# A change to a kernel

A Trainium2 kernel in raw Bass. Each change is traced through the code before it is run; then its result is given, and at the end why.

## The inputs

The reference program's inputs, by name, type and shape:

~~~text
x: float32 [32, 128, 128]
cond_1024: float32 [32, 128]
L0_cond_W: float32 [128, 256]
L0_cond_b: float32 [128]
L0_cond_alpha: float32 [128]
L0_attn_Wq: float32 [128, 128]
L0_attn_bq: float32 [128]
L0_attn_Wk: float32 [128, 128]
L0_attn_bk: float32 [128]
L0_attn_Wv: float32 [128, 128]
L0_attn_bv: float32 [128]
L0_attn_Wo: float32 [128, 128]
L0_attn_bo: float32 [128]
L0_attn_rel_k_emb: float32 [257, 8]
L0_attn_rel_v_emb: float32 [257, 8]
L0_cond2_Wx: float32 [128, 128]
L0_cond2_Wh: float32 [128, 128]
L0_cond2_b: float32 [128]
L0_ffn_router_w: float32 [8, 128]
L0_ffn_expert_w1: float32 [8, 512, 128]
L0_ffn_expert_b1: float32 [8, 512]
L0_ffn_expert_w2: float32 [8, 128, 512]
L0_ffn_expert_b2: float32 [8, 128]
~~~

## The kernel

This version passes the check below. Parts that the changes do not touch are left out, as marked.

~~~python
from contextlib import ExitStack
import concourse.bass as bass
from concourse import mybir
F32 = mybir.dt.float32
U32 = mybir.dt.uint32
I32 = mybir.dt.int32
ALU = mybir.AluOpType
ACT = mybir.ActivationFunctionType
AX = mybir.AxisListType
P = 128
B = 32
T = 128
D = 128
H = 16
DH = D // H
QUAD = 4
NHG = H // QUAD
BANK = 512
E = 8
FF = 512
FC = FF // P
TC = BANK // B
NCH = T // TC
JT = BANK // P
GB = 4
NG = B // GB
N = B * T
NT = N // P
CAP = N + P
NS = 71
NULL = NS - 2 * N // P
MT = NT + 1
REL = 2 * T - 1
LOWEST = -3.0e38
def build(nc, a):
    with ExitStack() as ctx:
        def sb(name, shape, dt=F32):
            return ctx.enter_context(nc.sbuf_tensor(name, shape, dt))
        def sem(name):
            return ctx.enter_context(nc.semaphore(name))
        s2_dram = nc.dram_tensor("s2_scratch", (H * B, T, T), F32).ap()
        ident = sb("ident", [P, P])
        q_all = sb("q_all", [P, B, T])
        wz, wh = sb("wz", [P, D]), sb("wh", [P, D])
        wq, wk, wv, wo = (sb(n, [P, D]) for n in ("wq", "wk", "wv", "wo"))
        wx2, wh2 = sb("wx2", [P, D]), sb("wh2", [P, D])
        cols = sb("cols", [P, 6])
        bv_bc = sb("bv_bc", [P, D])
        leak = sb("leak", [P, 1])
        hs = sb("hs", [P, T, B])
        k_all = sb("k_all", [P, B, T])
        wod, wf = sb("wod", [P, D]), sb("wf", [P, D])
        bias2 = sb("bias2", [P, 1])
        hc = sb("hc", [P, B])
        OT = q_all[:].rearrange("p b t -> p (b t)").rearrange("p (t b) -> p t b", b=B)
        xT = k_all[:].rearrange("p b t -> p (b t)").rearrange("p (t b) -> p t b", b=B)
        TOT = hs[:].rearrange("p t b -> p (t b)").rearrange("p (b h d) -> p b h d", h=H, d=DH)
# ... lines 58 to 64 stand in the diff
        V9 = sba("V9", [P, B, H, DH + 1])
        relv = sba("relv", [P, T, DH])
        scan = ctx.enter_context(ExitStack())
        def sbs(name, shape, dt=F32):
            return scan.enter_context(nc.sbuf_tensor(name, shape, dt))
        xT1 = sbs("xT1", [P, T, B])
        h0 = sbs("h0", [P, B])
        xz = [sbs(f"xz{i}", [P, TC, B, 2]) for i in range(2)]
        gl = sbs("gl", [P, B, 2])
        pre = sbs("pre", [P, B, 2])
        mask = sbs("mask", [P, QUAD])
        RK = sbs("RK", [P, REL])
        QD = [sbs(f"QD{i}", [P, QUAD, QUAD, B]) for i in range(3)]
        SETS = 4
        stage = [sbs(f"s2stage{i}", [P, NHG, QUAD, T]) for i in range(SETS)]
        banks = ctx.enter_context(nc.psum_tensor("banks", [P, 8 * BANK], F32))
        ps = [banks[:, i * BANK:(i + 1) * BANK] for i in range(8)]
# ... lines 82 to 99 left out
        s_kz = sem("key_blocks_cleared")
        s_kb = [sem(f"key_blocks_loaded{i}") for i in range(2)]
# ... lines 102 to 118 left out
        def load_keys(sp, g):
            for h in range(QUAD):
                sp.dma_start(KB[g % 2][h::QUAD, h], k_all[h::QUAD, 4 * g:4 * g + 4, :]).then_inc(s_kb[g % 2], 16)
        s2_in = s2_dram.rearrange("(h p r) q k -> q h p r k", h=H, r=2)
        def load_relative(sp, U):
            b, half = U // 2, U % 2
            src = s2_in[:, b % H:b % H + 1, half * HH:(half + 1) * HH, b // H:b // H + 1, :]
            sp.dma_start(s2t[U % RING][:], src.rearrange("q a p r k -> q (a p r) k")).then_inc(s_s2l[U % RING], 16)
        def values(pe, g, bank):
            for j in range(4):
                mm = pe.matmul(ps[bank][:, j * D:(j + 1) * D], hs[:, :, 4 * g + j], wv[:], start=True, stop=True)
            mm.then_inc(s_vps, 1)
        def copy_values(dve, g, bank):
            dve.wait_ge(s_vps, g + 1)
            dve.tensor_tensor(V9[:, 4 * g:4 * g + 4, :, 0:DH], ps[bank][:].rearrange("p (b h d) -> p b h d", b=4, d=DH),
                              bv_bc[:].rearrange("p (h d) -> p h d", d=DH).unsqueeze(1).broadcast_to([P, 4, H, DH]),
                              ALU.add).then_inc(s_vf, 1)
        def quad(G):
            return slice(QUAD * G, QUAD * G + QUAD)
        with nc.Block() as block:
            @block.sync
            def _(sp):
                for dst, src in ((wz[:], a["wz"]), (wh[:], a["wh"]), (h0[:], a["condT"]), (cols[:], a["cols"])):
                    sp.dma_start(dst, src).then_inc(s_scan_in, 16)
                sp.dma_start(xT1[:, 0:TC, :], a["xT"][:, 0:TC, :]).then_inc(s_x[0], 16)
                sp.dma_start(xz[0][:], a["xz"][:, 0:TC]).then_inc(s_xz[0], 16)
# ... lines 145 to 147 left out
                sp.dma_start(xT1[:, TC:, :], a["xT"][:, TC:, :]).then_inc(s_x[1], 16)
                sp.dma_start(xz[1][:], a["xz"][:, TC:2 * TC]).then_inc(s_xz[1], 16)
# ... lines 150 to 154 left out
                for G in range(NQ):
                    m = (G + 1) // QUAD
                    if (G + 1) % QUAD == 0 and 1 <= m < NCH - 1:
                        sp.wait_ge(s_pre, m * TC)
# ... lines 159 to 171 left out
            def _(pe):
                pe.wait_ge(s_scan_in, 16 * 4)
                def column_products(bank, lo, hi, w, moving, first, last):
                    for c in range(QUAD):
                        at = slice(32 * c, 32 * c + 32)
                        mm = pe.matmul(ps[bank][at, lo:hi], w[:, at], moving, start=first, stop=last,
                                       tile_position=(0, 32 * c), skip_group_check=True)
                    return mm
                def project(w, bank, G):
                    return column_products(bank, 0, QUAD * B, w, hs[:, quad(G), :], True, True)
                def input_sums(G):
                    if G == 0 or G == QUAD:
                        pe.wait_ge(s_x[G // QUAD], 16)
# ... lines 185 to 211 left out
                for t in range(T):
# ... lines 213 to 216 left out
                    column_products(SG % 2, k * B, (k + 1) * B, wh, state(t - 1), False, True).then_inc(s_gpre, 1)
# ... lines 218 to 234 left out
                for g in range(VG // 2):
# ... lines 236 to 240 left out
                    if g == 0:
                        pe.wait_ge(s_qf, NQ)
                        pe.matmul(ps[2][:, 0:D], wod[:], wx2[:], start=True, stop=True)
                        pe.matmul(ps[2][:, D:D + 1], wx2[:], cols[:, 4:5], start=True, stop=True).then_inc(s_wf, 1)
            @block.scalar
            def _(act):
# ... lines 247 to 255 left out
                for t in range(T):
# ... lines 257 to 261 left out
                    act.activation(hs[:, t, :], pre[:, :, 1], ACT.Tanh).then_inc(s_h, 1)
# ... lines 263 to 278 left out
                act.wait_ge(s_kz, 2)
# ... lines 280 to 283 left out
            def _(dve):
                dve.wait_ge(s_scan_in, 16 * 4)
                dve.tensor_scalar(leak[:], cols[:, 1:2], -1.0, 1.0, ALU.mult, ALU.add).then_inc(s_leak, 1)
                def copy_queries(G):
                    sums = ps[2][:, 0:QUAD * B].rearrange("p (t b) -> p t b", b=B)
                    dve.wait_ge(s_qps, G + 1)
                    dve.tensor_scalar(q_all[:, :, quad(G)].rearrange("p b t -> p t b"), sums, cols[:, 2:3], None,
                                      ALU.add).then_inc(s_qf, 1)
                def copy_scores(G, x):
# ... lines 293 to 296 left out
                    lo, hi = parts[x]
                    dve.tensor_copy(stage[G % SETS][:, lo:hi].rearrange("p g q k -> p (g q k)"),
                                    banks[:, (4 + lo) * BANK:(4 + hi) * BANK]).then_inc(s_s2c, 1)
                for t in range(T):
                    SG, k = t // QUAD, t % QUAD
                    G = SG - 2
                    if t % TC == 0:
                        dve.wait_ge(s_xz[t // TC % 2], 16 * (t // TC // 2 + 1))
                    dve.wait_ge(s_gate, t + 1)
                    dve.tensor_tensor_scan(pre[:].rearrange("p b x -> p (b x)"),
                                           xz[t // TC % 2][:, t % TC].rearrange("p b x -> p (b x)"),
                                           gl[:].rearrange("p b x -> p (b x)"), 0.0, ALU.mult, ALU.add)\
# ... lines 309 to 319 left out
                for h in (2, 3):
                    op = dve.tensor_scalar(QD[(NQ - 1) % 3][:, :, h, :],
                                           q_all[:, :, quad(NQ - 1)].rearrange("p b t -> p t b"),
                                           mask[:, h:h + 1], None, ALU.mult)
                op.then_inc(s_qe, 1)
                for G in (NQ - 2, NQ - 1):
                    dve.wait_ge(s_s2, G + 1)
                    dve.wait_ge(s_s2w[G % SETS], 16 * (G // SETS))
                    dve.tensor_copy(stage[G % SETS][:, 0:2].rearrange("p g q k -> p (g q k)"),
                                    banks[:, 4 * BANK:6 * BANK]).then_inc(s_s2e, 1)
# ... lines 330 to 332 left out
                dve.wait_ge(s_wf, 1)
                dve.tensor_copy(wf[:], ps[2][:, 0:D])
                dve.tensor_tensor(bias2[:], ps[2][:, D:D + 1], cols[:, 5:6], ALU.add).then_inc(s_wfc, 1)
            @block.gpsimd
# ... lines 337 to 343 stand in the diff
                    if G >= 3:
                        pool.wait_ge(s_s2, G - 2)
                    for h in range(QUAD if G < NQ - 1 else 2):
                        t = QUAD * (G + 1) + 1 + h // 2
                        if h % 2 == 0 and t < T:
                            pool.wait_ge(s_pre, t + 1)
                        op = pool.tensor_scalar(QD[G % 3][:, :, h, :], q_all[:, :, quad(G)].rearrange("p b t -> p t b"),
                                                mask[:, h:h + 1], None, ALU.mult)
# ... lines 352 to 355 left out
        def column_products(pe, bank, lo, hi, w, moving, first=True, last=True):
            for c in range(QUAD):
                at = slice(32 * c, 32 * c + 32)
                mm = pe.matmul(ps[bank][at, lo:hi], w[:, at], moving, start=first, stop=last,
# ... lines 360 to 367 stand in the diff
            UG = 2 * GB
            NU = NG * UG
            LEAD = 3
            PAIRS = B // 2
            QL = 32
            QJ = T // QL
            JOBS = 4
            JOB_AT = (1, 2, 3, 4)
            PIECE_AT = (5, 6, 8, 9)
# ... lines 377 to 382 stand in the diff
            w1e = sb4("w1e", [P, BANK])
            w2e = sb4("w2e", [P, GBH, QL])
# ... lines 385 to 390 stand in the diff
            s_sub = sem("maxima_subtracted")
            s_tr = sem("scores_transposed")
            s_exp = sem("numerators_ready")
            s_zero = sem("product_bank_cleared")
            s_w1 = sem("value_products_ready")
# ... lines 396 to 402 stand in the diff
            s_w2t = sem("relative_value_products_turned")
            s_w2n = sem("relative_value_products_normalised")
            s_tot = sem("totals_cleared")
            s_acc1 = sem("value_products_added")
            s_acc2 = sem("relative_value_products_added")
# ... lines 408 to 413 stand in the diff
                return 0 if g < 1 else 2 * (min(g, NG) - 1) + (sum(x % 2 == odd and x < s for x in JOB_AT) if g < NG else 0)
            def bank6_jobs(S):
                return max(0, (S - 1) // 2) + relative_jobs(S, 1)
            def w1_copied(b):
                return bank6_jobs(2 * b + 2) + 1
            def pieces_before(S):
                return sum(UG * (g + 1) + x < S for g in range(NG - 1)
                           for x in (PIECE_AT if g < NG - 2 else LAST_PIECE_AT))
            with nc.Block() as block:
                @block.sync
                def _(sp):
                    for U in range(RING // 2, NU):
                        if U >= RING:
                            sp.wait_ge(s_add, U - RING + 1)
                        load_relative(sp, U)
# ... lines 429 to 438 stand in the diff
                        pool.wait_ge(s_add, U + 1)
                        pool.tensor_tensor(sc[U % RING][:], sc[U % RING][:],
                                           mx[U % RING][:].unsqueeze(2).broadcast_to([P, HH, T]), ALU.subtract)\
                            .then_inc(s_sub, 1)
                    def add_value(b):
                        if b == 0:
                            pool.wait_ge(s_tot, 2)
# ... lines 446 to 461 stand in the diff
                    for U in range(LEAD):
                        shift(U)
                    for S in range(NU + 3):
                        if S + LEAD < NU:
# ... lines 466 to 468 left out
                        if S in (2, 3):
                            clear(S - 2)
                        if S >= 4 and S % 2 == 0:
# ... lines 472 to 479 stand in the diff
                        g = b // GB
                        if b % GB == 0:
                            pe.wait_ge(s_kb[g % 2], (g // 2 + 1) * (16 * QUAD))
                        if b:
                            pe.wait_ge(s_add, 2 * b)
                        for j in range(QUAD):
                            mm = pe.matmul(ps[j][:], q_all[32 * j:32 * j + 32, b, :],
                                           KB[g % 2][32 * j:32 * j + 32, :, b % GB, :], start=True, stop=True,
                                           tile_position=(32 * j, 0))
                            if j % 2:
                                mm.then_inc(s_s1, 1)
                    def turn_scores(U):
                        pe.wait_ge(s_sub, U + 1)
                        for x in range(2):
                            if U:
                                pe.wait_ge(s_exp, 2 * U - 1 + x)
                            blocked = ps[4 + x][:].rearrange("p (a q h x) -> p a h q x", a=2, h=2, x=2)
                            for j in range(4):
                                mm = pe.transpose(blocked[:, j // 2, j % 2], sc[U % RING][:, 4 * x + j, :], ident[:])
                            mm.then_inc(s_tr, 1)
                    def value_product(b):
                        S = 2 * b + 2
                        if b % GB == 0:
                            pe.wait_ge(s_vf, b // GB + 1)
                        if b == 0:
                            pe.wait_ge(s_zero, 1)
                        else:
                            pe.wait_ge(s_e6, bank6_jobs(S))
                        pe.wait_ge(s_exp, 2 * S)
                        for h in range(H):
                            i, j = h // QJ, h % QJ
                            bh = b % GB * H + h
                            mm = pe.matmul(ps[6][32 * j:32 * j + DH + 1, i * T:(i + 1) * T], V9[:, b, h, :],
                                           PT[b // GB % 2][:, bh // 2, 0:T // 2, bh % 2, :], start=True, stop=True,
                                           tile_position=(0, 32 * j))
                        mm.then_inc(s_w1, 1)
                    def relative_product(g, k, bank):
                        for ql in range(k * QPJ, (k + 1) * QPJ):
                            for j in range(QJ):
                                q = QL * j + ql
                                mm = pe.matmul(ps[bank][32 * j:32 * j + DH, ql % QPJ * GBH:(ql % QPJ + 1) * GBH],
                                               relv[:, T - 1 - q, :], PT[g % 2][:, :, q // 2, :, q % 2],
                                               start=True, stop=True, tile_position=(0, 32 * j))
                        mm.then_inc(s_w2, 1)
                    def turn_values(b):
                        pe.wait_ge(s_e6, w1_copied(b))
                        if b == 0:
                            pe.wait_ge(s_vf, VG)
                        else:
                            pe.wait_ge(s_wn, b)
# ... lines 530 to 534 left out
                    values(pe, VG // 2, 7)
                    content_scores(1)
                    for S in range(NU + 1):
                        g, s = S // UG, S % UG
                        if (S + LEAD) % 2 == 0 and S + LEAD < NU:
                            content_scores((S + LEAD) // 2)
                        if S < NU:
                            turn_scores(S)
                        if S + 1 < VG // 2:
                            pe.wait_ge(s_vf, VG // 2 + S + 1)
                            values(pe, VG // 2 + 1 + S, 7)
# ... lines 546 to 549 left out
                        if 1 <= g < NG and s in JOB_AT:
                            if s % 2:
                                pe.wait_ge(s_e6, bank6_jobs(S))
                            else:
                                pe.wait_ge(s_wn, (S - 2) // 2)
                            relative_product(g - 1, JOB_AT.index(s), 6 if s % 2 else 7)
                    pe.wait_ge(s_add, NU)
                    for k in range(JOBS):
# ... lines 558 to 572 stand in the diff
                    pe.wait_ge(s_otd, NG // 2)
                    pe.wait_ge(s_ot, NG // 2)
                    inputs_of_scan2(pe, 0, wf, OT, 0, TC, False).then_inc(s_in, 1)
                @block.vector
                def _(dve):
                    dve.memset(ps[6][:], 0.0).then_inc(s_zero, 1)
                    def scores(U):
                        r = U % RING
                        dve.wait_ge(s_s1, U + 1)
                        dve.wait_ge(s_s2l[r], (U // RING + 1) * 16)
                        if U >= RING:
                            dve.wait_ge(s_tr, (U - RING + 1) * 2)
                        for h in range(HH):
                            op = dve.tensor_tensor_reduce(out=sc[r][:, h, :],
                                                          in0=ps[2 * (U % 2) + h // 4][:, h % 4 * T:(h % 4 + 1) * T],
                                                          in1=s2t[r][:, h, :], scale=1.0, scalar=LOWEST, op0=ALU.add,
                                                          op1=ALU.max, accum_out=mx[r][:, h:h + 1])
                        op.then_inc(s_add, 1)
                    def normalise_values(b):
                        turned = ps[7][:].rearrange("p (h r) -> p h r", r=32)
                        at = rec[:, b * H:(b + 1) * H].unsqueeze(2)
                        dve.wait_ge(s_w1t, b + 1)
                        dve.reciprocal(at, turned[:, :, DH:DH + 1]).then_inc(s_rec, 1)
                        dve.wait_ge(s_rec, b + 1)
                        if b >= 2:
                            dve.wait_ge(s_acc1, b - 1)
                        dve.tensor_tensor(wn[b % 2][:], turned[:, :, 0:DH], at.broadcast_to([P, H, DH]), ALU.mult)\
                            .then_inc(s_wn, 1)
                    def turn_relative(n):
                        if n >= 2:
                            dve.wait_ge(s_acc2, n - 1)
                        dve.transpose(w2q[n % 2][:].rearrange("p h r -> p (h r)"),
                                      w2e[:, n % GB * H:(n % GB + 1) * H, :].rearrange("p h q -> p (h q)"))\
                            .then_inc(s_w2t, 1)
                    for U in range(LEAD):
                        scores(U)
                        if U == 0:
                            copy_values(dve, VG // 2, 7)
                    for S in range(NU + 3):
                        early = 1 <= S // UG < NG and S % UG in JOB_AT
                        if early and S % 2 == 0:
                            normalise_values((S - 4) // 2)
                        if S + LEAD < NU:
                            scores(S + LEAD)
                        if not early and S >= 4 and S % 2 == 0:
                            normalise_values((S - 4) // 2)
                        if S + 1 < VG // 2:
                            copy_values(dve, VG // 2 + 1 + S, 7)
# ... lines 621 to 632 stand in the diff
                    def numerators(U):
                        g, u = U // UG, U % UG
                        pairs = PT[g % 2][:, :, 0:T // 2].rearrange("p a q h x -> p a (q h x)")
                        if u == 0 and g >= 2:
                            act.wait_ge(s_w2, JOBS * (g - 1))
                        for x in range(2):
                            act.wait_ge(s_tr, 2 * U + x + 1)
                            act.activation(pairs[:, 2 * (2 * u + x):2 * (2 * u + x) + 2],
                                           ps[4 + x][:].rearrange("p (a r) -> p a r", a=2), ACT.Exp,
                                           scale=DH ** -0.5).then_inc(s_exp, 1)
                    def copy_relative(g, k, bank, done):
                        act.wait_ge(s_w2, JOBS * g + k + 1)
                        if k == 0 and g >= 1:
                            act.wait_ge(s_w2t, GB * g)
                        act.activation(w2e[:, :, k * QPJ:(k + 1) * QPJ],
                                       ps[bank][:].rearrange("p (q n) -> p n q", n=GBH), ACT.Copy).then_inc(done, 1)
                    for S in range(NU + 1):
                        g, s = S // UG, S % UG
                        if S < NU:
                            numerators(S)
                        if S >= 2 and S % 2 == 0:
                            b = (S - 2) // 2
                            act.wait_ge(s_w1, b + 1)
                            if b:
                                act.wait_ge(s_w1t, b)
# ... lines 658 to 680 stand in the diff
        hops = hops.rearrange("p (v k) -> p v k", k=SEG)
        ones = sb("ones", [P, P])
        pad = sb("pad", [P, E + NULL, D + 1])
        wts = sb("wts", [P, 2, NT])
        tab = sb("tab", [P, 2, NS], I32)
        ends = sb("ends", [P, E], I32)
        gt = sb("gt", [P, E, MT])
# ... lines 688 to 691 left out
        begun = sb("begun", [P, NCH + 1, E])
        fresh = sb("fresh", [P, SEG])
        passed = sb("passed", [P, SEG])
        shift = sb("shift", [P, SEG])
        jumps = [sb(f"jumps{i}", [P, 2, n + 2]) for i, n in enumerate((E, SEG))]
        value = sb("value", [P, 2])
        spread = sb("spread", [P, 2, P])
        rows = [sb(f"rows{i}", [P, 2 * JT, D + 1]) for i in range(2)]
# ... lines 700 to 708 left out
        both = sb("both", [P, JT, E])
        exs = sb("exs", [P, 2, JT, E])
        er = sb("er", [P, 2, JT])
        pos = sb("pos", [P, JT, E])
        offs = sb("offs", [P, JT + 1, E])
        slotf = sb("slotf", [P, 2, JT])
        s_xrow = sem("residual_rows_loaded")
# ... lines 716 to 722 stand in the diff
        s_pad = sem("padding_rows_ready")
        s_null = sem("unused_tiles_written")
        s_lg = sem("logits_ready")
        s_rt = sem("state_rows_ready")
# ... lines 727 to 749 left out
        assert NA <= (2 * CA * BANK - E * (P - 1)) // P and NB >= 2 * N // P + E - 1 - NA
        def tiles_until(c):
            return 2 * (max(c, CA - 1) + 1) * BANK // P + E - 1
        def before(m, j):
            return h2[m % 2][:, j - 1, :] if j else h2[1 - m % 2][:, TC - 1, :] if m else hc[:]
        def chunks(step):
            for m in range(NCH + 1):
                step(m, m < NCH, m >= 1)
        xr = [sb(f"xr{i}", [P, D + 1]) for i in range(RX)]
        yr = [sb(f"yr{i}", [P, D]) for i in range(RX)]
# ... lines 760 to 787 left out
        RY = 4
        yb = [sb(f"yb{i}", [P, 2, JT, D]) for i in range(RY)]
# ... lines 790 to 798 left out
        assert all(COMBINE + JT * c >= loaded_behind(c) - RX + 4 for c in range(NCH - 1))
# ... lines 800 to 804 left out
        def scatter_step(c, k):
            return (c + 1) * TC + 11 + 2 * k
        behind_scan = [(NCH - 2, k) for k in range(2 * JT) if scatter_step(NCH - 2, k) >= T]
        left_over = behind_scan + [(NCH - 1, k) for k in range(2 * JT)]
        scatter_tiles = dict(zip((1, 2, 4, 5, 7, 9, 11, 13, 15, 17, 19, 21, 23), left_over, strict=True))
        assert scatter_tiles[9] == (NCH - 1, 0) and scatter_step(NCH - 3, 2 * JT - 1) < T
# ... lines 811 to 817 stand in the diff
                sp.wait_ge(s_null, 16)
                for e in range(E):
                    sp.wait_ge(s_h2, (e // 2 + 1) * TC + 1)
                    sp.dma_start(w1a[:, e], a["w1b1"][:, e]).then_inc(s_win, 16)
# ... lines 822 to 826 left out
                def load(t):
                    i, k = t // RX, t % RX
                    first = sp.value_load(tab[0:1, 1, t:t + 1], min_val=0, max_val=E * CAP + (NULL - 1) * P)
# ... lines 830 to 839 left out
                def store(c, sums, lo=0, hi=JT):
                    sp.wait_ge(s_sum, sums)
                    sp.dma_start(rows_out[c][:, lo:hi], x1r[:, c * JT + lo:c * JT + hi, :]).then_inc(s_out, 16)
                for t in range(NS):
                    if t == NA:
                        sp.wait_ge(s_fill, 16 * E)
                        for o in range(2):
                            sp.wait_ge(s_sc[o], NCH // 2 * 16 * 2 * JT)
# ... lines 848 to 853 left out
                    for c in range(NCH - 1):
# ... lines 855 to 858 left out
                for c in range(NCH - 1):
# ... lines 860 to 863 left out
                load_outputs(NCH - 1)
                for c in range(NCH - 1):
                    if COMBINE + JT * (c + 1) >= NS:
                        store(c, c + 1)
                store(NCH - 1, NCH, 0, JT // 2)
                store(NCH - 1, NCH + 1, JT // 2, JT)
                sp.wait_ge(s_out, 16 * (NCH + 1))
            @block.tensor
            def _(pe):
                def step(m, scan_on, route_on):
                    r, o = m % 2, 1 - m % 2
                    if not scan_on:
                        pe.wait_ge(s_h2, T + 1)
                    if m == 1:
                        pe.wait_ge(s_init, 1)
                    for j in range(TC):
# ... lines 880 to 886 stand in the diff
                                inputs_of_scan2(pe, m + 1, wf, OT, 4 * (j - 11), 4, False)
                            if j in (0, 1, 10, 15):
                                k = (0, 1, 10, 15).index(j)
                                if k == 0 and m >= 2:
                                    pe.wait_ge(s_x1r, m - 1)
                                outputs = OT[:, m * TC + 4 * k:m * TC + 4 * k + 4, :].rearrange("p t b -> p (t b)")
                                mm = column_products(pe, 6 - m % 2, k * P, (k + 1) * P, outputs, wo[:])
                                if k == JT - 1:
                                    mm.then_inc(s_y, 1)
                        if scan_on and j in (5, 9, 13):
                            if j == 5 and m == 0:
                                pe.wait_ge(s_rin, 16)
                            if j == 5 and 1 <= m < NCH - 1:
                                pe.wait_ge(s_ea, m)
                            if j == 5 and m == NCH - 1:
# ... lines 902 to 907 left out
                        def rows_of(k):
                            mm = column_products(pe, at_rt, k * P, (k + 1) * P, states(o, k), ident[:])
# ... lines 910 to 915 left out
                        if 2 <= j < 2 + JT:
                            if scan_on:
                                rows_of(j - 2)
                            elif j == 2:
# ... lines 920 to 926 stand in the diff
                    return h2[r][:].rearrange("p t b -> p (t b)")[:, k * P:(k + 1) * P]
                def logits(c, k):
                    mm = column_products(pe, 2 if c < NCH - 1 else 7, k * E, (k + 1) * E, states(c % 2, k), rwT[:])
                    if k == JT - 1:
                        mm.then_inc(s_lg, 1)
                def positions(c, bank, lo):
                    pe.wait_ge(s_sel, c + 1)
                    chosen = both[:].rearrange("p j e -> p (j e)")
                    column_products(pe, bank, lo, lo + JT * E, upper, chosen)
                    column_products(pe, bank, lo + JT * E, lo + 2 * JT * E, ones, chosen).then_inc(s_pos, 1)
# ... lines 937 to 943 left out
                def turn(i, k, s):
                    pe.wait_ge(s_xr[k % RX], i * 16 + 16)
                    pe.wait_ge(s_xt, s + 1)
                    pe.transpose(ps[k % 2][:, 0:P], xr[k % RX][:, 0:D], ident[:]).then_inc(s_tx, 1)
# ... lines 948 to 958 left out
                def step(i, k, s, has_next, has_second):
# ... lines 960 to 963 left out
                    if isinstance(s, int) and s == 4:
                        positions(NCH - 1, 7, JT * E)
# ... lines 966 to 970 left out
                    for f in range(FC):
                        mm = pe.matmul(ps[4 + k % 2][:, 0:D], hid[k % 2][:, f, :], w2b[k % 2][:, f * D:(f + 1) * D],
# ... lines 973 to 976 left out
            def _(act):
                act.sem_inc(s_h2, 1)
                def step(m, scan_on, route_on):
                    r = m % 2
                    for j in range(TC):
# ... lines 982 to 988 stand in the diff
                            act.activation(ex[:], lg[:], ACT.Exp).then_inc(s_eb, 1)
                chunks(step)
                act.preload_act_table_set("gelu_and_others")
# ... lines 992 to 1001 left out
                def weights(k, s):
# ... lines 1003 to 1005 left out
                    act.activation(w1b[k % 2][:].unsqueeze(1), w1a[:, bass.ds(e, 1), :], ACT.Copy).then_inc(s_w1, 1)
# ... lines 1007 to 1018 left out
                act.wait_ge(s_ea, NCH)
                act.activation(ex[:], lg[:], ACT.Exp).then_inc(s_eb, 1)
            @block.gpsimd
            def _(pool):
                pool.wait_ge(s_rin, 16)
                pool.memset(ones[:], 1.0)
                pool.memset(pad[:, :, 0:D], 0.0)
                pool.tensor_copy(pad[:, :, D].bitcast(U32), padid[:]).then_inc(s_pad, 1)
# ... lines 1027 to 1047 left out
                def step(i, k, s, has_next, has_second):
# ... lines 1049 to 1052 left out
                    if isinstance(s, int) and s in scatter_tiles:
                        c, n = scatter_tiles[s]
                        if (c, n) == (NCH - 1, 0):
                            pool.wait_ge(s_slot, NCH + 1)
# ... lines 1057 to 1061 left out
            def _(dve):
                dve.sem_inc(s_slot, 1)
                dve.wait_ge(s_rin, 16)
# ... lines 1065 to 1067 left out
                dve.tensor_copy(offs[:, 0, :], ebase[:]).then_inc(s_init, 1)
                dve.wait_ge(s_init, 1)
                def add_rows(m):
                    at = x1r[:, m * JT:(m + 1) * JT, :]
                    dve.tensor_tensor(at, at, bo_bc[:].unsqueeze(1).broadcast_to([P, JT, D]), ALU.add).then_inc(s_bo, 1)
                    dve.wait_ge(s_y, m + 1)
                    dve.wait_ge(s_bo, m + 1)
                    dve.tensor_tensor(at, ps[6 - m % 2][:].rearrange("p (j d) -> p j d", d=D), at, ALU.add).then_inc(s_x1r, 1)
# ... lines 1076 to 1084 left out
                def tile_values(i):
                    tlink(dve.tensor_reduce(value[:], jumps[i][:], AX.X, ALU.add))
                    dve.tensor_tensor(spread[:], ident[:].unsqueeze(1).broadcast_to([P, 2, P]),
                                      value[:].unsqueeze(2).broadcast_to([P, 2, P]), ALU.mult).then_inc(s_val, 1)
# ... lines 1089 to 1143 left out
                def choose(c, bank, part):
# ... lines 1145 to 1157 left out
                    if part == 2:
# ... lines 1159 to 1162 left out
                        dve.tensor_tensor(both[:], sel[:, 0], sel[:, 1], ALU.add).then_inc(s_sel, 1)
                def state_rows(c, bank, part):
                    to = rows[c % 2]
# ... lines 1166 to 1173 left out
                def slots(c, bank, lo, part):
                    if part == 0:
                        dve.wait_ge(s_pos, c + 1)
                        totals = ps[bank][:, lo + JT * E:lo + 2 * JT * E].rearrange("p (j e) -> p j e", e=E)
                        for j in range(JT):
                            link(c, dve.tensor_tensor(offs[:, j + 1, :], offs[:, j, :], totals[:, j, :], ALU.add))
                    if part == 1:
                        link(c, dve.tensor_tensor(pos[:], ps[bank][:, lo:lo + JT * E].rearrange("p (j e) -> p j e", e=E),
                                                  offs[:, 0:JT, :], ALU.add))
                        dve.tensor_copy(offs[:, 0, :], offs[:, JT, :])
                        link(c, dve.tensor_tensor(exs[:], sel[:], pos[:].unsqueeze(1).broadcast_to([P, 2, JT, E]), ALU.mult))
                    if part == 2:
                        dve.tensor_reduce(slotf[:], exs[:], AX.X, ALU.add).then_inc(s_slotf, 1)
                        dve.wait_ge(s_slotf, c + 1)
                        dve.tensor_copy(slotu[c % 2][:], slotf[:].rearrange("p x j -> p (x j)")).then_inc(s_slot, 1)
                def weights(c):
                    dve.wait_ge(s_eb, c + 1)
                    dve.tensor_reduce(small[:, 0, :], ex[:], AX.X, ALU.add)
                    link(c, dve.tensor_tensor(exs[:], sel[:], ex[:].unsqueeze(1).broadcast_to([P, 2, JT, E]), ALU.mult))
                    link(c, dve.tensor_reduce(er[:], exs[:], AX.X, ALU.add))
                    link(c, dve.tensor_tensor(small[:, 1, :], er[:, 0], er[:, 1], ALU.add))
                    link(c, dve.scalar_tensor_tensor(out=small[:, 2, :], in0=small[:, 0, :], scalar=1e-9,
                                                     in1=small[:, 1, :], op0=ALU.mult, op1=ALU.add))
                    link(c, dve.reciprocal(small[:, 3, :], small[:, 2, :]))
                    op = dve.tensor_tensor(wts[:, :, c * JT:(c + 1) * JT], er[:],
                                           small[:, 3, :].unsqueeze(1).broadcast_to([P, 2, JT]), ALU.mult)
                    if c == NCH - 1:
                        link(c, op)
                def step(m, scan_on, route_on):
# ... lines 1203 to 1206 left out
                    c = m - 1
                    k[0] = 0
                    for part in range(3):
                        choose(c, 2, part)
# ... lines 1211 to 1217 stand in the diff
                    count(begun[:, c + 1, :], 0, ALU.is_gt, lambda op: link(c, op))
                    assert k[0] == VLINKS, k
                    if c == CA - 1:
                        early_table(0)
# ... lines 1222 to 1229 left out
                def route_last(s):
                    c = NCH - 1
# ... lines 1232 to 1237 left out
                    elif s < 8:
                        slots(c, 7, JT * E, s - 5)
# ... lines 1240 to 1259 left out
                def add_choices(c, part, last):
                    held = yb[c % RY]
# ... lines 1262 to 1279 left out
                for s in range(NS):
# ... lines 1281 to 1293 left out
                    dve.tensor_tensor(yr[slot][:], ps[4 + s % 2][:, 0:D], w2b[s % 2][:, FC * D:], ALU.add).then_inc(s_yr, 1)
# ... lines 1295 to 1353 left out
~~~

## The check

Each version is built for the chip and then run in the instruction-level simulator with its race detector on. The run must end, and the outputs must be finite and agree with the reference within bounds. A version can fail by a data race, a semaphore race, a deadlock, NaN or inf, wrong values, a read of memory that it has not written, or a refusal by the build. The simulator fills memory that was never written with NaN and refuses most reads of bytes that still belong to an earlier tile.

## Change 1, to the kernel above

~~~diff
--- before.py
+++ after.py
@@ -58,7 +58,8 @@
         att = ctx.enter_context(ExitStack())
         def sba(name, shape, dt=F32):
             return att.enter_context(nc.sbuf_tensor(name, shape, dt))
-        KB = [sba(f"KB{i}", [P, QUAD, QUAD, T]) for i in range(2)]
+        kb_home = sb("kb_home", [P, 2, QUAD * QUAD * T])
+        KB = [kb_home[:, i].rearrange("p (h b t) -> p h b t", h=QUAD, b=QUAD) for i in range(2)]
         HH = H // 2
         RING = 4
         s2t = [sba(f"s2t{i}", [P, HH, T]) for i in range(RING)]
@@ -337,7 +338,7 @@
             def _(pool):
                 pool.memset(V9[:, :, :, DH:], 1.0)
                 for i in range(2):
-                    pool.memset(KB[i][:], 0.0).then_inc(s_kz, 1)
+                    pool.memset(kb_home[:, i], 0.0).then_inc(s_kz, 1)
                 pool.wait_ge(s_att_in, 16 * 4)
                 def block_queries(G):
                     pool.wait_ge(s_qf, G + 1)
@@ -360,8 +361,16 @@
                                tile_position=(0, 32 * c), skip_group_check=True)
             return mm
         def inputs_of_scan2(pe, m, w, columns, lo, n, first):
-            return column_products(pe, m % 2, lo * B, (lo + n) * B, w,
+            return column_products(pe, SB[m % 2], lo * B, (lo + n) * B, w,
                                    columns[:, m * TC + lo:m * TC + lo + n, :], first and lo == 0, False)
+        SEG = NCH * E
+        widths = {"rwT": E, "upper": P, "iota": E, "ebase": E, "marks": E * MT, "hops": 2 * SEG, "turns": 2,
+                  "padid": E + NULL, "destf": 2 * JT, "bo": D}
+        packed = kb_home[:].rearrange("p i x -> p (i x)")[:, 0:sum(widths.values())]
+        s_rin = sem("router_inputs_loaded")
+        s_xc = sem("later_inputs_loaded_again")
+        XT0 = 2 * TC
+        SB = (4, 1)
         with ExitStack() as st4:
             def sb4(name, shape, dt=F32):
                 return st4.enter_context(nc.sbuf_tensor(name, shape, dt))
@@ -377,6 +386,9 @@
             LAST_PIECE_AT = (5, 6, 7, 7)
             QPJ = QL // JOBS
             GBH = GB * H
+            XT_AT = (NU - 6, NU - 4)
+            LAST = (B - 4, B - 2, B - 3, B - 1)
+            TOT_BANKS = (5, 6, 7, 0, 1, 2, 3, 5)
             PT = [sb4(f"PT{i}", [P, GBH // 2, T // 2 + 1, 2, 2]) for i in range(2)]
             sc = [sb4(f"sc{i}", [P, HH, T]) for i in range(RING)]
             mx = [sb4(f"mx{i}", [P, HH]) for i in range(RING)]
@@ -385,6 +397,8 @@
             w2q = [sb4(f"w2q{i}", [P, H, 32]) for i in range(2)]
             wn = [sb4(f"wn{i}", [P, H, DH]) for i in range(2)]
             rec = sb4("rec", [P, B * H])
+            last_turned = [w2q[0], w2q[1]] + [sc[i][:].rearrange("p h k -> p (h k)")[:, 0:H * 32]
+                                              .rearrange("p (h r) -> p h r", r=32) for i in range(2)]
             s_xb = sem("inputs_loaded_again")
             s_s1 = sem("content_scores_ready")
             s_add = sem("scores_summed_and_maxima_ready")
@@ -396,7 +410,6 @@
             s_w2 = sem("relative_value_products_ready")
             s_e6 = sem("product_bank_copied")
             s_e7 = sem("second_product_bank_copied")
-            s_e2 = sem("last_relative_products_copied")
             s_w1t = sem("value_products_turned")
             s_rec = sem("reciprocals_ready")
             s_wn = sem("value_products_normalised")
@@ -408,6 +421,8 @@
             s_tt = sem("attention_outputs_turned")
             s_ot = sem("attention_outputs_copied")
             s_otd = sem("attention_outputs_copied_by_vector")
+            s_lastn = sem("last_relative_products_normalised")
+            s_accd = sem("last_relative_products_added")
             s_in = sem("first_inputs_of_scan2_ready")
             def relative_jobs(S, odd):
                 g, s = S // UG, S % UG
@@ -429,10 +444,15 @@
                         if U % UG == UG // 2 and 0 < U // UG < NG - 1:
                             sp.wait_ge(s_s1, UG * (U // UG))
                             load_keys(sp, U // UG + 1)
-                    for i in range(2):
-                        sp.wait_ge(s_kb[i], NG // 2 * 16 * QUAD)
-                    sp.dma_start(xT[:], a["xT"]).then_inc(s_xb, 16)
-                    sp.wait_ge(s_xb, 16)
+                        if U in XT_AT:
+                            m = XT_AT.index(U)
+                            for i in range(2):
+                                sp.wait_ge(s_kb[i], NG // 2 * 16 * QUAD)
+                            sp.dma_start(xT[:, m * TC:(m + 1) * TC, :], a["xT"][:, m * TC:(m + 1) * TC, :]).then_inc(s_xb, 16)
+                    sp.wait_ge(s_s1, NU)
+                    sp.dma_start(packed, a["packed"]).then_inc(s_rin, 16)
+                    sp.wait_ge(s_xb, 16 * len(XT_AT))
+                    sp.wait_ge(s_rin, 16)
                 @block.gpsimd
                 def _(pool):
                     def shift(U):
@@ -446,16 +466,18 @@
                         pool.wait_ge(s_wn, b + 1)
                         pool.wait_ge(s_acc2, pieces_before(2 * b + 4))
                         pool.tensor_tensor(TOT[:, b], TOT[:, b], wn[b % 2][:], ALU.add).then_inc(s_acc1, 1)
-                    def add_relative(n, values):
+                    def add_relative(p, values, n=None, held=None):
+                        n = p if n is None else n
+                        held = w2q[p % 2] if held is None else held
                         to = TOT[:, n % 2 * H:(n % 2 + 1) * H, n // 2, :]
-                        turned = w2q[n % 2][:, :, 0:DH]
-                        pool.wait_ge(s_w2t, n + 1)
+                        turned = held[:, :, 0:DH]
+                        pool.wait_ge(s_w2t, p + 1)
                         pool.wait_ge(s_rec, n + 1)
                         pool.tensor_tensor(turned, turned, rec[:, n * H:(n + 1) * H].unsqueeze(2)
                                            .broadcast_to([P, H, DH]), ALU.mult).then_inc(s_w2n, 1)
-                        pool.wait_ge(s_w2n, n + 1)
+                        pool.wait_ge(s_w2n, p + 1)
                         pool.wait_ge(s_acc1, values)
-                        pool.tensor_tensor(to, to, w2q[n % 2][:, :, 0:DH], ALU.add).then_inc(s_acc2, 1)
+                        pool.tensor_tensor(to, to, turned, ALU.add).then_inc(s_acc2, 1)
                     def clear(i):
                         at = slice(i * B // 2, (i + 1) * B // 2)
                         pool.memset(TOT[:, at], 0.0).then_inc(s_tot, 1)
@@ -472,8 +494,8 @@
                             add_value((S - 4) // 2)
                         for n in range(pieces_before(S), pieces_before(S + 1)):
                             add_relative(n, min((S - 4) // 2 + 1, B))
-                    for n in range(GB * (NG - 1), GB * NG):
-                        add_relative(n, B)
+                    for i in range(GB - 1):
+                        add_relative(B - GB + i, B, LAST[i], last_turned[i])
                 @block.tensor
                 def _(pe):
                     def content_scores(b):
@@ -558,15 +580,22 @@
                         relative_product(NG - 1, k, k)
                         if k == 0:
                             turn_values(B - 1)
-                    pe.wait_ge(s_e2, JOBS)
-                    pe.wait_ge(s_xb, 16)
+                    pe.wait_ge(s_exp, 2 * NU)
+                    pe.wait_ge(s_xb, 16 * len(XT_AT))
                     inputs_of_scan2(pe, 0, wx2, xT, 0, TC, True)
                     pe.wait_ge(s_acc1, B)
-                    pe.wait_ge(s_acc2, B)
+                    pe.wait_ge(s_acc2, B - 2)
+                    pe.wait_ge(s_e6, w1_copied(B - 1))
+                    pe.wait_ge(s_wn, B)
                     for c in range(NG):
-                        if c >= 4:
-                            pe.wait_ge(s_otd if c % 2 else s_ot, c // 2 - 1)
-                        turned = ps[4 + c % 4][:].rearrange("p (t b) -> p b t", b=GB)
+                        if c == 3:
+                            pe.wait_ge(s_w2t, B)
+                        if c == NG // 2:
+                            pe.wait_ge(s_acc2, B - 1)
+                            pe.wait_ge(s_accd, 1)
+                        if c == NG - 1:
+                            pe.wait_ge(s_ot, 1)
+                        turned = ps[TOT_BANKS[c]][:].rearrange("p (t b) -> p b t", b=GB)
                         for j in range(GB):
                             mm = pe.transpose(turned[:, j], TOT[:, GB * c + j].rearrange("p h d -> p (h d)"), ident[:])
                         mm.then_inc(s_tt, 1)
@@ -621,12 +650,25 @@
                         for n in range(pieces_before(S), pieces_before(S + 1)):
                             dve.wait_ge(s_e7, relative_jobs(UG * (n // GB + 1) + UG - 1, 0))
                             turn_relative(n)
-                    dve.wait_ge(s_e2, JOBS)
-                    for n in range(GB * (NG - 1), GB * NG):
-                        turn_relative(n)
+                    dve.wait_ge(s_w2, JOBS * NG)
+                    products = banks[:, 0:JOBS * BANK].rearrange("p (q n) -> p n q", n=GBH)
+                    for i in range(GB):
+                        if i < 2:
+                            dve.wait_ge(s_acc2, B - GB - 1 + i)
+                        n = LAST[i]
+                        dve.transpose(last_turned[i][:], products[:, n % GB * H:(n % GB + 1) * H, :]).then_inc(s_w2t, 1)
+                    n = LAST[-1]
+                    held = last_turned[-1][:, :, 0:DH]
+                    dve.wait_ge(s_w2t, B)
+                    dve.tensor_tensor(held, held, rec[:, n * H:(n + 1) * H].unsqueeze(2).broadcast_to([P, H, DH]), ALU.mult)\
+                        .then_inc(s_lastn, 1)
+                    dve.wait_ge(s_lastn, 1)
+                    dve.wait_ge(s_acc1, B)
+                    to = TOT[:, n % 2 * H:(n % 2 + 1) * H, n // 2, :]
+                    dve.tensor_tensor(to, to, held, ALU.add).then_inc(s_accd, 1)
                     for c in range(1, NG, 2):
                         dve.wait_ge(s_tt, c + 1)
-                        dve.tensor_copy(OT[:, :, GB * c:GB * (c + 1)], ps[4 + c % 4][:].rearrange("p (t b) -> p t b", b=GB))\
+                        dve.tensor_copy(OT[:, :, GB * c:GB * (c + 1)], ps[TOT_BANKS[c]][:].rearrange("p (t b) -> p t b", b=GB))\
                             .then_inc(s_otd, 1)
                 @block.scalar
                 def _(act):
@@ -658,23 +700,17 @@
                             act.activation(w1e[:], ps[6][:], ACT.Copy).then_inc(s_e6, 1)
                         if 1 <= g < NG and s in JOB_AT:
                             copy_relative(g - 1, JOB_AT.index(s), 6 if s % 2 else 7, s_e6 if s % 2 else s_e7)
-                    for k in range(JOBS):
-                        copy_relative(NG - 1, k, k, s_e2)
                     for c in range(0, NG, 2):
                         act.wait_ge(s_tt, c + 1)
-                        act.activation(OT[:, :, GB * c:GB * (c + 1)], ps[4 + c % 4][:].rearrange("p (t b) -> p t b", b=GB),
+                        act.activation(OT[:, :, GB * c:GB * (c + 1)], ps[TOT_BANKS[c]][:].rearrange("p (t b) -> p t b", b=GB),
                                        ACT.Copy).then_inc(s_ot, 1)
         att.close()
-        SEG = NCH * E
         x1r = sb("x1r", [P, NT, D])
         xg_dram = nc.dram_tensor("expert_inputs", (E * CAP + NULL * P, D + 1), F32).ap()
         yg_dram = nc.dram_tensor("expert_outputs", (2 * N + (E + NULL) * P, D), F32).ap()
         h2 = [sb(f"h2_{i}", [P, TC, B]) for i in range(2)]
         w1a = sb("w1a", [P, E, FF + FC])
         w2all = sb("w2all", [P, E, FC * D + D])
-        widths = {"rwT": E, "upper": P, "iota": E, "ebase": E, "marks": E * MT, "hops": 2 * SEG, "turns": 2,
-                  "padid": E + NULL, "destf": 2 * JT, "bo": D}
-        packed = sb("packed", [P, sum(widths.values())])
         rwT, upper, iota, ebase, marks, hops, turns, padid, destf, bo_bc = (
             packed[:, sum(list(widths.values())[:i]):sum(list(widths.values())[:i + 1])] for i in range(len(widths)))
         marks = marks.rearrange("p (e m) -> p e m", m=MT)
@@ -716,7 +752,6 @@
         s_bo = sem("output_bias_added")
         s_y = sem("output_projection_ready")
         s_x1r = sem("residual_rows_ready")
-        s_rin = sem("router_inputs_loaded")
         s_win = sem("expert_weights_loaded")
         s_r = sem("scan2_sums_ready")
         s_h2 = sem("scan2_state_ready")
@@ -811,7 +846,7 @@
         with nc.Block() as block:
             @block.sync
             def _(sp):
-                sp.dma_start(packed[:], a["packed"]).then_inc(s_rin, 16)
+                sp.dma_start(xT[:, XT0:, :], a["xT"][:, XT0:, :]).then_inc(s_xc, 16)
                 sp.dma_start(x1r[:], a["xrow"]).then_inc(s_xrow, 16)
                 sp.wait_ge(s_pad, 1)
                 sp.dma_start(xg_dram[E * CAP:, :].rearrange("(n p) w -> p n w", p=P), pad[:, E:, :]).then_inc(s_null, 16)
@@ -880,7 +915,9 @@
                         if scan_on:
                             t = m * TC + j
                             pe.wait_ge(s_h2, t + 1)
-                            column_products(pe, r, j * B, (j + 1) * B, wh2, before(m, j), False, True).then_inc(s_r, 1)
+                            column_products(pe, SB[r], j * B, (j + 1) * B, wh2, before(m, j), False, True).then_inc(s_r, 1)
+                            if m == 1 and j == 6:
+                                pe.wait_ge(s_xc, 16)
                             if 6 <= j < 10 and m + 1 < NCH:
                                 inputs_of_scan2(pe, m + 1, wx2, xT, 4 * (j - 6), 4, True)
                             if 11 <= j < 15 and m + 1 < NCH:
@@ -920,7 +957,7 @@
                                 for k in range(JT):
                                     rows_of(k)
                         if j == 7 and scan_on:
-                            positions(c, 4, 0)
+                            positions(c, 0, 0)
                         if j == 15 and scan_on and c == CA:
                             table_rows(0)
                 def states(r, k):
@@ -982,7 +1019,7 @@
                         if scan_on:
                             t = m * TC + j
                             act.wait_ge(s_r, t + 1)
-                            act.activation(h2[r][:, j, :], ps[r][:, j * B:(j + 1) * B], ACT.Tanh,
+                            act.activation(h2[r][:, j, :], ps[SB[r]][:, j * B:(j + 1) * B], ACT.Tanh,
                                            bias=bias2[:]).then_inc(s_h2, 1)
                         if route_on and scan_on and j == 5:
                             act.wait_ge(s_ea, m)
@@ -1211,7 +1248,7 @@
                     for part in range(2):
                         state_rows(c, 3, part)
                     for part in range(3):
-                        slots(c, 4, 0, part)
+                        slots(c, 0, 0, part)
                     if c == CA:
                         early_table(1)
                     weights(c)
~~~

### Trace

1. Hunks in order.
- KB becomes two views of `kb_home` ([P,2,2048], 16 KiB), held in ctx rather than att.
- The memsets take `kb_home[:, i]`.
- Scan-2 sums move to banks `SB=(4,1)`. `packed` becomes the head of kb_home. `s_rin` moves up, and `s_xc` and `XT0` are new.
- New `XT_AT`, `LAST`, `TOT_BANKS` and `last_turned` (w2q0, w2q1, halves of sc0 and sc1).
- `s_e2` goes; `s_lastn` and `s_accd` come.
- SP loads xT chunks 0 and 1 inside its loop, then `packed`.
- Pool's `add_relative` takes (p, values, n, held), and its last loop has three trips.
- PE's tail has new waits and banks.
- DVE transposes the last products straight from banks 0-3 and adds the last one itself.
- ACT loses four copies.
- In block 3 SP loads the rest of xT, PE waits on `s_xc`, and positions/slots move from bank 4 to bank 0.

2. `packed` size: TC=16, NCH=8, SEG=64, MT=33, NULL=7. The widths are 8+128+8+8+264+128+2+15+8+128 = 697 of 4096 floats, so it fits and lies in KB[0]. Are keys still being read when it lands? `sp.wait_ge(s_s1, NU)`: each content_scores(b) increments twice, so 2·32 = 64 = NU, and the last increment is on the last matmul of b=31. The Trainium skill says matmuls start and complete in program order, so every KB read is over. The key DMAs into KB are waited through `s_kb` = 256.

3. Views: `KB[g % 2][h::QUAD, h]` and `[32*j:32*j+32, :, b % GB, :]` index the 4-D view exactly as they indexed the tensor. The memset covers the same bytes, and `s_kz` still reaches 2. Block 3 slices `packed` as before, and its printed pool and DVE code wait for `s_rin` 16. SP also waits for it at the end of block 2.

4. Space: the attention phase has the same total, since kb_home only replaces KB and last_turned adds nothing. The last phase grows by 16384−2788 = 13596 B. Its printed tensors come to roughly 170 KB including yb, but RX and several buffers are left out, so the total cannot be formed. Nothing printed exceeds the limit.

5. xT overwrites k_all. XT_AT=(58,60). The last load_keys is issued at U=52 (g=6 loads 7). At U=58 SP waits both `s_kb` for 4·16·4 = 256, which is all four loads of each parity, so k_all has no reader left. PE waits `s_xb` for 32, the full count of two DMAs, before it reads chunk 0. In block 3, m=0 prepares chunk 1 (t 16..31, loaded). m=1, j=6 waits `s_xc` before chunk 2 (t from 32), and later chunks follow on the same engine.

6. Bank 4 as the scan-2 sum bank: its last reader in attention is the x=0 exponential. `pe.wait_ge(s_exp, 2 * NU)` = 128 equals the total of 2·64. The group starts there, and no total goes to bank 4, so the later wf matmuls accumulate onto intact bits.

7. Totals, bank by bank.
- c=0 takes bank 5, whose reader is the x=1 exponential; the same wait covers it.
- c=1 takes bank 6. w1_copied(31) = 31+14+1 = 46, and s_e6 totals 32+14 = 46, so every copy is done.
- c=2 takes bank 7, last read by normalise_values(31); `s_wn` ≥ 32.
- c=3 takes bank 0, where DVE is the reader; `s_w2t` ≥ 32 is 28 plus 4. Banks 1, 2 and 3 follow under the same wait.
- c=7 returns to bank 5, and `s_ot` ≥ 1 is ACT's copy of c=0.

8. Is TOT complete at each transpose? n even writes b 0..15 and n odd writes b 16..31, at head n//2. LAST=(28,30,29,31). s_acc2 = 30 means n=28 and 30 are done, so c=0..3 (b<16) is complete. At c=4, s_acc2 = 31 adds n=29 and `s_accd` adds n=31. Value adds are all in by `s_acc1` = 32.

9. Pool's last trips: p=28,29,30 wait s_w2t 29,30,31, matching DVE's order i=0,1,2. s_w2n moves 28→31 in step with p+1. `s_rec` ≥ n+1 ≤ 31 holds, since DVE finishes b=31 before the transposes. DVE's add for n=31 touches TOT[:,16:32,15,:] while Pool may touch head 14 of those b or head 15 of b<16, so the bytes are disjoint. DVE waits `s_acc1` B first, which orders it after the value adds.

10. Reuse of holders: w2q0 was last used by n=26, and DVE waits s_acc2 ≥ 27. w2q1 was last used by n=27, and the wait is ≥ 28. sc0 and sc1 last served U=60 and 61, read by PE transposes. DVE's `s_w2` ≥ 32 comes from later PE matmuls, so those reads completed.

11. Transpose from PSUM: products is "p (q n) -> p n q" with n=64 over 2048 floats, so the slice is [P,16,32] with steps 1 and 64. That equals the old w2e layout, where bank k held q 8k..8k+7. Each quadrant's partitions 8..31 were not written by these products but hold finite content scores, so no NaN arises there. The Trainium skill says VectorE may read PSUM at element alignment and that trn2 reads several banks in one instruction. The old call flattened both operands to 2-D and the new one passes 3-D; the Trainium skill does not say whether the builder accepts that. Element order is the same. No other engine is in banks 0-3 then: PE holds back at c=3, and ACT's copies of c=4 and c=6 there wait on `s_tt`, which PE posts only after that.

12. Deadlock? DVE's tail waits s_w2 32 (PE jobs waiting only on scores and exponentials), s_acc2 28 (Pool pieces at S=63) and s_acc1 32. None waits on PE's totals. PE at c=4 waits for accd, which precedes DVE's first s_tt wait. ACT waits only on s_tt.

13. Block 3 banks: tanh reads `ps[SB[r]]`, matching the writes. positions(c) in bank 0 for c ≤ 6 waits `s_sel` c+1, posted by DVE after slots(c-1). Does the expert phase's first turn into bank 0 race with slots(6)? turn waits `s_xr`, whose load reads tab. The printed DVE order puts `early_table(1)` at c == CA after slots(c). CA's definition and s_xt's setter are left out, so the print does not settle whether that orders it. Bank 4's first expert write follows PE's `s_h2` ≥ T+1. The bank used by table_rows is left out.

14. Weighing: no printed line yields a fault. The riskiest new access is DVE's 3-D transpose out of banks 0-3, closed for order by `dve.wait_ge(s_w2, JOBS * NG)` and, for the next writer, by `pe.wait_ge(s_w2t, B)`. Remaining doubt is a builder refusal of that operand or an unseen bank user. The forecast is a pass.

Verdict before the run: it passes the check (chance of passing: 74 in 100).

### Result

The version passed the check. It also gave the right result on a Trainium2 chip.

## Why change 1 passed

A near version failed with a data race:

~~~text
PsumBankConflict: PSUM bank conflict (core 0): Activation READ(banks) and the earlier PE WRITE(banks) both use PSUM bank 4, partitions 0-31, and nothing orders them: the earlier instruction is PE instruction #3791 and engine Activation is only synchronized with PE instructions through #3790.
Prior Instruction I-9535 :  PE Matmult out=[dt.float32@banks_set+2176:[[4096, 32], [1, 128]]] in=[dt.float32@q_all_set+128:[[4096, 128], [1, 128]], dt.float32@wf_set:[[128, 128], [1, 32]]] start_tensor_calc=False stop_tensor_calc=False tile_size=(128, 32) tile_position=(0, 0) 
[cut]
~~~

From that version to this one:

~~~diff
--- before.py
+++ after.py
@@ -602,5 +602,5 @@
                     pe.wait_ge(s_otd, NG // 2)
                     pe.wait_ge(s_ot, NG // 2)
-                    inputs_of_scan2(pe, 0, wf, OT, 0, 4, False).then_inc(s_in, 1)
+                    inputs_of_scan2(pe, 0, wf, OT, 0, TC, False).then_inc(s_in, 1)
                 @block.vector
                 def _(dve):
@@ -917,6 +917,4 @@
                             pe.wait_ge(s_h2, t + 1)
                             column_products(pe, SB[r], j * B, (j + 1) * B, wh2, before(m, j), False, True).then_inc(s_r, 1)
-                            if m == 0 and j < 3:
-                                inputs_of_scan2(pe, 0, wf, OT, 4 * (j + 1), 4, False)
                             if m == 1 and j == 6:
                                 pe.wait_ge(s_xc, 16)
~~~

The easy place to break is bank 4, the new home of scan 2's even chunks through `SB = (4, 1)`. ACT reads it with `ps[SB[r]][:, j * B:(j + 1) * B]` at every step of m=0.

This version finishes the wf sums before the scan with `inputs_of_scan2(pe, 0, wf, OT, 0, TC, False).then_inc(s_in, 1)`. During m=0, PE then writes bank 4 only in the step's wh2 products. `pe.wait_ge(s_h2, t + 1)` puts these after the previous tanh, and `s_r` puts the next tanh after them. Inputs for chunk 1 go to bank 1.

The near version summed only four time steps there, and issued the rest after the `s_r` increment at m=0, j=0 to 2. The message's output offset 2176 is 4·512+128, so bank 4, column 128; `q_all_set+128` is t=4 of OT. That is the j=0 trip, column group 0. #3790 is likely the wh2 matmul that carries `s_r`; #3791 follows it, and no wait keeps it from ACT's read.

The rule, from the message and the skill's PSUM page, is that two engines must be ordered per bank and 32-partition quadrant, even at disjoint columns. The skill says such a clash raises `PSUM_COLLISION`; no chip run of the near version is shown.

The trace in hindsight. The forecast was right. One printed step is false in part: step 12 says the PE jobs behind `s_w2` wait "only on scores and exponentials", but `turn_values(B - 1)` stands between the first and second of the last four jobs and waits on `s_e6` and on `s_wn` ≥ 31, and the jobs inside the loop wait on those two as well. ACT and DVE post both before their tails, so the step's conclusion of no deadlock stands. Recounted: 697 floats for `packed`, 46 for `s_e6`, 28 plus 4 for `s_w2t`, 128 for `s_exp`.

Steps 6 and 13 come nearest to the deciding place. Step 6 clears bank 4 before scan 2, but step 13 closes the scan's use with "matching the writes" and never tests PE against ACT inside m=0, where the near version failed. The riskiest access named in step 14 was another one.

The pass settles the doubts over the 3-D transpose (step 11), the last phase's space (step 4) and unseen bank users for this run. Step 4's "roughly 170 KB" counts printed tensors alone and recounts to about 167.5 KB.

To carry over. When accumulation into a PSUM bank is split or moved, list each PE write issued after the semaphore that releases another engine's read, and require an order per bank and quadrant even where the columns differ.
